# A change to a kernel

A Trainium2 kernel in raw Bass. Each change is traced through the code before it is run; then its result is given, and at the end why.

## The inputs

The reference program's inputs, by name, type and shape:

~~~text
x: float32 [128, 128, 256]
adj: float32 [128, 128, 128]
L0_gnn_W1: float32 [512, 256]
L0_gnn_b1: float32 [512]
L0_gnn_gamma: float32 [512]
L0_gnn_beta: float32 [512]
L0_gnn_W2: float32 [256, 512]
L0_gnn_b2: float32 [256]
L1_gnn_W: float32 [256, 256]
L1_gnn_a: float32 [512, 1]
L2_gnn_Wv: float32 [256, 256]
L2_gnn_bv: float32 [256]
L2_gnn_aw: float32 [512, 1]
L2_gnn_ab: float32 [1]
L2_gnn_Wk: float32 [3, 256, 256]
L2_gnn_bk: float32 [3, 256]
L3_gnn_W_qk: float32 [128, 256]
L3_gnn_W_v: float32 [256, 256]
~~~

## The kernel

This version passes the check below. Parts that the changes do not touch are left out, as marked.

~~~python
from contextlib import ExitStack
import concourse.bass as bass
from concourse import mybir
F32 = mybir.dt.float32
F32R = mybir.dt.float32r
ALU = mybir.AluOpType
ACT = mybir.ActivationFunctionType
AX_X = mybir.AxisListType.X
EPS_LN = 1e-5
EPS_SUM = 1e-12
SLOPE = 0.2
NEG_INF = -9.0e15
TINY = 1.2e-38
EMPTY = 1e-30
P = 128
class Round:
    def __init__(self, i, groups, G, steady=False):
        self.i, self.G, self.total, self.steady = i, G, groups * G, steady
# ... lines 19 to 29 left out
    def front(self, k):
        return self._value(self.i, k)
    def mid(self, k):
        return self._value(self.i - 1, k)
# ... lines 34 to 39 left out
def wait(eng, sem, value):
    if value is not None:
        eng.wait_ge(sem, value)
def gnn_stack(nc, x, adjT, w1T, w2T, cols, rows, l1_w, l2_wv, l2_wk, wvT, wqkT, out):
    N, C, D = x.shape
    DH = w1T.shape[1]
    KC = D // P
    HC = DH // P
    G = 4
# ... lines 49 to 52 left out
    assert C == P and G * C == 512 and GROUPS > FIRST_STEADY + 1
# ... lines 54 to 61 left out
    with ExitStack() as ctx:
        def sb(name, *shape):
            return ctx.enter_context(nc.sbuf_tensor(name, [P, *shape], F32))
# ... lines 65 to 68 left out
        ps = ctx.enter_context(nc.psum_tensor("ps", [P, 8, 512], F32))
# ... lines 70 to 75 left out
        w2s = split("w2", HC, D)
        cols_sb = sb("cols_sb", 3, HC)
# ... lines 78 to 85 left out
        adj_f = sb("adj_f", G, C)
        adj_m = sb("adj_m", G, C)
        adj_l = sb("adj_l", G, C)
        inc_T = sb("inc_T", G, C)
        cnt = sb("cnt", 2, G)
        binc_T = sb("binc_T", G, C + 1)
        pen = sb("pen", G, C)
        stats = sb("stats", 4, G, 6)
        mv = sb("mv", 4, G, 2)
        var_e = sb("var_e", 5, G)
        rs = sb("rs", 5, G)
        h0 = sb("h0", G, D)
        xb = sb("xb", G, D)
        res0 = sb("res0", G, D)
        deg = sb("deg", 3, G)
        s_sb = sb("s_sb", G, C)
        gt = sb("gt", G, C)
        nmr = sb("nmr", 2, G)
        yTs = split("yT", KC, G * C)
        hT = sb("hT", HC, G * C)
        hTs = split("hT", HC, G * C)
        hsq = sb("hsq", HC + 2, G * C)
        sq, hs = hsq[:, 0:HC, :], hsq[:, HC:HC + 2, :]
        hst = sb("hst", G)
        hmean = sb("hmean", 2, G)
        z = sb("z", G, D)
        x1 = sb("x1", G, D)
        h = sb("h", G, D)
        h1Ts = split("h1T", G, KC, C)
        wh12 = sb("wh12", G, 2)
# ... lines 116 to 122 stand in the diff
        el = sb("el", G, D)
        x2 = sb("x2", G, D)
        h2Ts = split("h2T", G, KC, C)
        p2 = sb("p2", G, D + 1)
        sij = sb("sij", G, 2)
        sjc = sb("sjc", 2, G)
        zb = sb("zb", G, C)
        alT = sb("alT", G, C)
        p1 = sb("p1", G, D)
        p0 = sb("p0", G, D)
        rsum = sb("rsum", 2, G)
        x3n = sb("x3n", G, D)
        x3 = sb("x3", G, D)
        h3Ts = split("h3T", G, KC, C)
        vqk = sb("vqk", G, D + 2 * ATT)
        qak = sb("qak", G, ATT)
        wrow = sb("wrow", G)
        wex = sb("wex", C)
        wsm = sb("wsm", 4)
        wn = sb("wn", G)
        wcol = sb("wcol", G)
# ... lines 144 to 149 left out
            return flat[:, at:at + n].rearrange(f"p ({dims}) -> p {dims}", **dict(zip(dims.split()[:-1], sizes)))
        raw_w1 = stage(x2, 0, "c n", KC, DH)
        raw_w2 = stage(x4, 0, "c n", HC, D)
        w2c = stage(x3, 0, "c n", HC, D)
        raw_l1 = stage(p1, 0, "c n", KC, D)
        raw_wv = stage(alT, 0, "c n", KC, D)
        raw_wk = stage(vqk, 0, "k c n", 3, KC, D)
        raw_l3 = stage(x3n, 0, "c n", KC, D + 2 * ATT)
        raw_rows = stage(p0, 0, "n", 4 * D)[0:1]
        raw_bv = stage(el, 0, "n", D)[0:1]
        raw_bk = stage(el, D, "n", D)[0:3]
        bv_rep = stage(zb, 0, "n", D)
        scrap = stage(zb, D, "n", D)
        names = """
        x_loaded adj_f_loaded adj_m_loaded adj_l_loaded stored
        rows_loaded cols_loaded w1_loaded w2_loaded b2_loaded l1_loaded wv_loaded wk_loaded l3_loaded
        consts_made pool_zero rows_used table_loaded w1_ready w2_scaled w2_bias w2_mean w2_centred w2_hi w2_ready
        weights_hi weights_lo q_scaled a_spread aw_spread dotted cols_hi cols_ready
        counted inv_b binc_ready pen_ready x_read
        st0 ag0 h0_ready var0 rs0_ready xb_ready
# ... lines 170 to 176 stand in the diff
        st3 ag3 h3_ready var3 rs3_ready h3T_ready h3T_copied h3T_lo vqk_ready vqk_copied ak_ready qak_ready w_ready
        wT_ready wmax_ready wex_ready wz_ready wn_ready wback_ready wcol_ready vw_ready x4_ready
        """.split()
        S = {n: sem(n) for n in names}
        def rounds(eng, body, first=None):
            if first:
                first(Round(-1, GROUPS, G))
            for i in range(FIRST_STEADY):
                body(Round(i, GROUPS, G))
            with eng.Fori(FIRST_STEADY, GROUPS - 1) as i:
                body(Round(i, GROUPS, G, steady=True))
            for i in range(GROUPS - 1, GROUPS + 3):
                body(Round(i, GROUPS, G))
        block = ctx.enter_context(nc.Block())
        def group(t, n):
            if isinstance(n, int):
                return t[n * G:(n + 1) * G].rearrange("g p d -> p g d")
            return t[bass.ds(n * G, G)].rearrange("g p d -> p g d")
        @block.sync
        def _(sp):
# ... lines 197 to 240 left out
        def _(pe):
# ... lines 242 to 245 left out
            def split_product(dst, lhsT, rhs, chunks, late, *lo_ready):
                high_passes(dst, lhsT, rhs, chunks, late)
                for sem_, value in lo_ready:
                    wait(pe, sem_, value)
                return low_pass(dst, lhsT, rhs, chunks, late)
            def high_passes(dst, lhsT, rhs, chunks, late):
                for a, b in ((0, 0), (late, 1 - late)):
                    for c in range(chunks):
                        pe.matmul(dst, lhsT(a, c), rhs(b, c), start=(a == b == c == 0), stop=False)
            def low_pass(dst, lhsT, rhs, chunks, late):
                for c in range(chunks):
                    last = pe.matmul(dst, lhsT(1 - late, c), rhs(late, c), start=False, stop=(c == chunks - 1))
                return last
            def row_sum(dst, col, rhs):
                product(dst, lambda c: col(c).broadcast_to((P, P)), rhs, HC).then_inc(S["w2_bias"], 1)
# ... lines 261 to 264 left out
            def first_mean(r):
                pe.wait_ge(S["w2_scaled"], HC)
                product(ps[:, 3, D:2 * D], lambda c: mean_w[:], lambda c: w2c[:, c, :],
                        HC).then_inc(S["w2_mean"], 1)
# ... lines 269 to 280 left out
            def next_s(r, b):
                wait(pe, S["x1_ready"], r.front(2 * b + 2))
                for g in (2 * b, 2 * b + 1):
                    pe.wait_ge(S["binc_ready"], r.next(g + 1))
                    product(ps[:, 4 + g // 2, (g % 2) * (C + 1):(g % 2 + 1) * (C + 1)],
# ... lines 286 to 288 left out
            def next_d(r):
                pe.wait_ge(S["deg_ready"], r.next(G))
                wait(pe, S["vb_ready"], r.mid(2))
                for g in range(G):
                    last = spread(ps[:, 0, g * C:(g + 1) * C], deg[:, 2, g:g + 1])
                last.then_inc(S["rd_spread"], G)
            def next_y(r, c):
                wait(pe, S["vb_ready"], r.mid(G))
                if c == 0:
                    wait(pe, S["q_ready"], r.front(G))
                else:
                    wait(pe, S["vqk_copied"], r.late(3))
                pe.wait_ge(S["gt_ready"], r.next(G))
                for g in range(G):
                    pe.wait_ge(S["h0_ready"], r.next(g + 1))
                    last = product(ps[:, 1 + c, g * C:(g + 1) * C], lambda k: h0[:, g, c * P:(c + 1) * P],
                                   lambda k: gt[:, g, :], 1)
                last.then_inc(S["yT_ready"], 2)
            U_BANKS = (5, 6, 7, 1)
            def front_w1(r, hc):
                if not r.steady and r.i == 0:
# ... lines 310 to 316 stand in the diff
                              lambda b, c: yTs[b][:, c, :], KC,
                              1, (S["yT_lo"], r.front(G))).then_inc(S["u_ready"], 1)
            def late_h3(r, b):
                wait(pe, S["p1_copied"], r.mid(2 * b + 2))
                if not r.has_mid and b == 1:
                    wait(pe, S["wcol_ready"], r.tail(G))
                if b == 0:
                    wait(pe, S["hT_ready"], r.front(G))
                transposes(S["h3_ready"], r.late, (1, 2), S["h3T_ready"], b)
            def mid_h2(r, b):
                pe.wait_ge(S["x2_ready"], r.mid(2 * b + 2))
                transposes(S["h2_ready"], r.mid, (0, 4), S["h2T_ready"], b)
            def front_h1(r, b):
                wait(pe, S["vqk_copied"], r.late(b + 1))
                wait(pe, S["hT_hi"], r.front(b + 2))
                transposes(S["h1_ready"], r.front, (6, 7), S["h1T_ready"], b)
            def transposes(h_ready, value, banks, ready, b):
                for g in (2 * b, 2 * b + 1):
                    pe.wait_ge(h_ready, value(g + 1))
                    for c in range(KC):
                        last = pe.transpose(ps[:, banks[b], ((g % 2) * KC + c) * P:((g % 2) * KC + c + 1) * P],
                                            h[:, g, c * P:(c + 1) * P], ident[:])
                    last.then_inc(ready, 1)
            def mid_p2(r, g):
# ... lines 341 to 346 left out
                else:
                    wait(pe, S["hT_hi"], r.front(g))
                split_product(ps[:, 4 + g, 0:D + 2], lambda a, c: h2Ts[a][:, g, c, :],
                              lambda b, c: wl2s[b][:, c, K2:K2 + D + 2], KC,
                              0, (S["h2T_lo"], r.mid(2 * (g // 2) + 2))).then_inc(S["p2_ready"], 1)
            def mid_p1(r, g):
                if not r.steady and r.i == 1:
                    pe.wait_ge(S["weights_lo"], 4)
                    pe.wait_ge(S["cols_ready"], 5)
                if g < 2:
                    wait(pe, S["hT_ready"], r.front(G))
                else:
                    wait(pe, S["wcol_ready"], r.tail(G))
                pe.wait_ge(S["h2T_copied"], r.mid(2 * (g // 2) + 2))
                split_product(ps[:, 1 + g // 2, (g % 2) * D:(g % 2 + 1) * D], lambda a, c: h2Ts[a][:, g, c, :],
                              lambda b, c: wl2s[b][:, c, K1:K1 + D], KC,
                              0, (S["h2T_lo"], r.mid(2 * (g // 2) + 2))).then_inc(S["p1_ready"], 1)
            def mid_b2(r):
                pe.wait_ge(S["sij_ready"], r.mid(G))
                pe.wait_ge(S["p2_copied"], r.mid(1))
                for g in range(G):
# ... lines 368 to 373 stand in the diff
                    pe.wait_ge(S["w2_ready"], 1)
                if b == 0:
                    wait(pe, S["wex_ready"], r.tail(G))
# ... lines 377 to 385 stand in the diff
                if g == 0:
                    wait(pe, S["h2T_lo"], r.mid(2))
                for k, t in enumerate((hs, sq)):
                    last = product(ps[:, 0, 2 * g + k:2 * g + k + 1], lambda c: t[:, 0, g * C:(g + 1) * C],
                                   lambda c: ones[:, 0:1], 1)
                last.then_inc(S["hsums_ready"], 1)
            def mid_ap(r, g):
                pe.wait_ge(S["al_ready"], r.mid(G))
                pe.wait_ge(S["p2_copied"], r.mid(g + 1))
                wait(pe, *((S["hvar_ready"], r.front(G)), (S["h3T_lo"], r.late(2)), (S["h3T_lo"], r.late(G)),
                           (S["z_ready"], r.front(2)))[g])
                if not r.has_late and 0 < g < 3:
                    wait(pe, S["p1_copied"], r.mid(2 * g))
                product(ps[:, g, 0:D + 1], lambda c: alT[:, g, :], lambda c: p2[:, g, :],
                        1).then_inc(S["ap_ready"], 1)
            VQK_BANKS = (6, 7, 2, 3)
            def late_vqk(r, g):
                if not r.steady and r.i == 2:
                    pe.wait_ge(S["weights_lo"], 5)
                if not r.has_mid and g == 2:
# ... lines 406 to 409 left out
                split_product(ps[:, VQK_BANKS[g], 0:D + 2 * ATT], lambda a, c: h3Ts[a][:, g, c, :],
# ... lines 411 to 422 left out
            def mid_p0(r, g):
                pe.wait_ge(S["z1_ready"], r.mid(3 + g // 2))
                split_product(ps[:, 2 + g // 2, (g % 2) * D:(g % 2 + 1) * D], lambda a, c: h2Ts[a][:, g, c, :],
                              lambda b, c: wl2s[b][:, c, K0:K0 + D], KC,
                              0, (S["h2T_lo"], r.mid(G))).then_inc(S["p0_ready"], 1)
            def front_wh(r, b):
                free = ((S["deg_ready"], r.next(G)), (S["deg_ready"], r.next(G)), (S["h1T_lo"], r.front(2)),
                        (S["h1T_lo"], r.front(G)))
                if not r.steady and r.i == 0:
                    pe.wait_ge(S["weights_lo"], 1)
                    pe.wait_ge(S["cols_ready"], 5)
                pe.wait_ge(S["h1T_copied"], r.front(2 * b + 2))
                parts = [(ps[:, 4 + g, 0:D + 2], lambda a, c, g=g: h1Ts[a][:, g, c, :],
                          lambda b, c: wl1s[b][:, c, :], KC, 0) for g in (2 * b, 2 * b + 1)]
                if b == 0:
                    for k in range(2):
                        wait(pe, *free[k])
                        high_passes(*parts[k])
                    pe.wait_ge(S["h1T_lo"], r.front(2))
                    for k in range(2):
                        low_pass(*parts[k]).then_inc(S["wh_ready"], 1)
                else:
                    for k in range(2):
                        wait(pe, *free[2 + k])
                        split_product(*parts[k], (S["h1T_lo"], r.front(G))).then_inc(S["wh_ready"], 1)
            def front_b1(r):
                pe.wait_ge(S["wh12_ready"], r.front(G))
                wait(pe, S["vb_ready"], r.mid(G))
                for g in range(G):
# ... lines 452 to 458 stand in the diff
                product(ps[:, 4 * (g // 2), (g % 2) * D:(g % 2 + 1) * D], lambda c: pT[:, g, :],
                        lambda c: wh[:, g, :], 1).then_inc(S["att_ready"], 1)
            def late_ak(r):
                pe.wait_ge(S["vqk_copied"], r.late(G))
                pe.wait_ge(S["adj_l_loaded"], r.loads(r.i - 2))
                for g in range(G):
                    last = product(ps[:, 3, g * ATT:(g + 1) * ATT], lambda c: adj_l[:, g, :],
                                   lambda c: vqk[:, g, D + ATT:D + 2 * ATT], 1)
                last.then_inc(S["ak_ready"], G)
            def tail_row(r):
                pe.wait_ge(S["w_ready"], r.tail(G))
                pe.transpose(ps[0:G, 3, 256:256 + C], wrow[:], ident[:]).then_inc(S["wT_ready"], G)
            def tail_turn(r):
                pe.wait_ge(S["wn_ready"], r.tail(G))
                wait(pe, S["yT_lo"], r.front(G))
                pe.transpose(ps[:, 2, 0:G], wex[0:G, :], ident[0:G, 0:G]).then_inc(S["wback_ready"], G)
            def body(r):
                if r.has_front:
                    front_w1(r, 0)
                    front_w1(r, 1)
                if r.has_tail:
                    tail_row(r)
                if r.has_front:
                    front_w1(r, 2)
                    front_w1(r, 3)
                if r.has_mid:
                    mid_h2(r, 0)
                    mid_h2(r, 1)
                if not r.steady and r.i == 0:
                    second_rows(r)
# ... lines 489 to 494 stand in the diff
                    tail_turn(r)
                if r.has_mid:
                    mid_p2(r, 0)
                    mid_p2(r, 1)
                    mid_p2(r, 2)
# ... lines 500 to 510 stand in the diff
                if r.has_late:
                    late_h3(r, 0)
                if r.has_front:
                    front_sums(r, 0)
                    front_sums(r, 1)
                    front_sums(r, 2)
                    front_sums(r, 3)
                if r.has_late:
                    late_h3(r, 1)
# ... lines 520 to 525 stand in the diff
                    mid_ap(r, 2)
                    mid_ap(r, 3)
                if r.has_front:
                    front_c2(r, 0)
                    front_c2(r, 1)
                    front_c2(r, 2)
                if r.has_late:
                    late_vqk(r, 1)
                if r.has_front:
                    front_c2(r, 3)
                if r.has_mid:
                    mid_az(r, 0)
                    mid_az(r, 1)
                    mid_p0(r, 0)
                    mid_p0(r, 1)
                if r.has_next:
                    next_s(r, 0)
                if r.has_mid:
                    mid_p0(r, 2)
                if r.has_next:
                    next_s(r, 1)
# ... lines 547 to 585 left out
        def _(act):
            def scaled(dst, src, scale):
                return act.activation(dst, src, ACT.Copy, scale=scale)
            def copy_vqk(r, g, b):
# ... lines 590 to 593 left out
                scaled(vqk[:, g, :], ps[:, b, 0:D + 2 * ATT], rs[:, 3, g:g + 1]).then_inc(S["vqk_copied"], 1)
# ... lines 595 to 599 left out
            def copy_u(r, hc):
                act.wait_ge(S["u_ready"], r.front(hc + 1))
                kinds = [(hT, "hT_ready"), (hTs[0], "hT_hi")]
                for dst, ready in kinds[::-1] if hc == HC - 1 else kinds:
                    act.activation(dst[:, hc, :], ps[:, U_BANKS[hc], :], ACT.Relu,
                                   bias=cols_sb[:, 0, hc:hc + 1]).then_inc(S[ready], 1)
            def tail_exp(r):
                act.wait_ge(S["wmax_ready"], r.tail(G))
                act.activation(wex[0:G, :], ps[0:G, 3, 256:256 + C], ACT.Exp, bias=wsm[0:G, 0:1],
                               accum_out=wsm[0:G, 1:2]).then_inc(S["wex_ready"], G)
# ... lines 610 to 612 left out
            def copy_h1T(r, b):
                act.wait_ge(S["h1T_ready"], r.front(2 * b + 2))
                act.activation(h1Ts[0][:, 2 * b:2 * b + 2], ps[:, 6 + b, :], ACT.Relu).then_inc(S["h1T_copied"], 2)
            def weigh(r, b):
# ... lines 617 to 619 left out
                for g in (2 * b, 2 * b + 1):
                    scaled(x4[:, g, :], vqk[:, g, 0:D], wcol[:, g:g + 1]).then_inc(S["vw_ready"], 1)
            def copy_p2(r, g):
                act.wait_ge(S["sij_ready"], r.mid(G))
                scaled(p2[:, g, 0:D], ps[:, 4 + g, 0:D], rs[:, 2, g:g + 1]).then_inc(S["p2_copied"], 1)
            def exp_edges(r, b):
                act.wait_ge(S["sjc_ready"], r.mid(G))
                act.wait_ge(S["b2_spread"], r.mid(G))
                for g in (2 * b, 2 * b + 1):
                    act.activation(zb[:, g, :], ps[:, 4, g * C:(g + 1) * C], ACT.Exp, bias=sjc[:, 1, g:g + 1],
                                   scale=SLOPE).then_inc(S["zb5_ready"], 1)
                for g in (2 * b, 2 * b + 1):
                    act.activation(ps[:, 4, g * C:(g + 1) * C], ps[:, 4, g * C:(g + 1) * C], ACT.Exp,
                                   bias=sjc[:, 0, g:g + 1]).then_inc(S["eb_ready"], 1)
            def keep_x3(r):
                wait(act, S["x4_ready"], r.tail(G))
                act.wait_ge(S["x3_ready"], r.late(G))
                act.activation(x3[:], x3n[:], ACT.Copy).then_inc(S["x3_moved"], G)
            def norm_x(r, b):
                act.wait_ge(S["nmr_ready"], r.next(G))
                wait(act, S["res0_ready"], r.front(G))
                for g in (2 * b, 2 * b + 1):
                    act.activation(h0[:, g, :], x_in[:, g, :], ACT.Relu, bias=nmr[:, 1, g:g + 1],
                                   scale=rs[:, 0, g:g + 1]).then_inc(S["h0_ready"], 1)
            def copy_s(r, b):
                act.wait_ge(S["s_ready"], r.next(2 * b + 2))
                act.activation(s_sb[:, 2 * b:2 * b + 2, :],
                               ps[:, 4 + b, 0:2 * (C + 1)].rearrange("p (g c) -> p g c", g=2)[:, :, 0:C],
                               ACT.Copy).then_inc(S["s_copied"], 2)
# ... lines 649 to 654 stand in the diff
                    act.activation(pT[:, g, :], pT[:, g, :], ACT.Exp, bias=qmax[:, g:g + 1],
                                   accum_out=zsum[:, g:g + 1]).then_inc(S["pT_ready"], 1)
            def elu_exp(r, b):
                act.wait_ge(S["ea_ready"], r.front(2 * b + 2))
                act.activation(ps[:, 4 * b, :], ps[:, 4 * b, :], ACT.Exp).then_inc(S["el_ready"], 2)
            def copy_h3T(r, b):
                act.wait_ge(S["h3T_ready"], r.late(2 * b + 2))
                act.activation(h3Ts[0][:, 2 * b:2 * b + 2], ps[:, 1 + b, :], ACT.Relu).then_inc(S["h3T_copied"], 2)
            def copy_yT(r, c):
                act.wait_ge(S["yT_ready"], r.next(2 * c + 2))
                act.activation(yTs[0][:, c, :], ps[:, 1 + c, :], ACT.Copy).then_inc(S["yT_copied"], 2)
            def copy_p1(r, b):
                act.wait_ge(S["rs2_ready"], r.mid(G))
                act.wait_ge(S["p1_ready"], r.mid(2 * b + 2))
                for g in (2 * b, 2 * b + 1):
                    scaled(p1[:, g, :], ps[:, 1 + b, (g % 2) * D:(g % 2 + 1) * D],
                           rs[:, 2, g:g + 1]).then_inc(S["p1_copied"], 1)
            def copy_p0(r, b):
                wait(act, S["x3_ready"], r.late(G))
                act.wait_ge(S["p0_ready"], r.mid(2 * b + 2))
                for g in (2 * b, 2 * b + 1):
                    scaled(p0[:, g, :], ps[:, 2 + b, (g % 2) * D:(g % 2 + 1) * D],
                           rs[:, 2, g:g + 1]).then_inc(S["p0_copied"], 1)
            def body(r):
# ... lines 679 to 714 left out
                if r.has_mid:
                    copy_p0(r, 0)
                if r.has_next:
                    copy_s(r, 0)
                if r.has_late:
                    copy_vqk(r, 1, 7)
                if r.has_next:
                    copy_s(r, 1)
                if r.has_front:
                    copy_h1T(r, 0)
                if r.has_mid:
                    copy_p0(r, 1)
                if r.has_front:
                    copy_h1T(r, 1)
                if r.has_next:
                    norm_x(r, 0)
                if r.has_late:
                    keep_x3(r)
                if r.has_next:
                    norm_x(r, 1)
# ... lines 735 to 740 stand in the diff
                if r.has_next:
                    copy_yT(r, 0)
                if r.has_front:
                    softmax(r, 1)
                if r.has_mid:
                    relu_p0(r)
                if r.has_next:
                    copy_yT(r, 1)
                if r.has_front:
                    elu_exp(r, 0)
                    elu_exp(r, 1)
            def w1_hi():
                act.wait_ge(S["w1_loaded"], 16)
                act.activation(w1s[0][:], raw_w1, ACT.Copy).then_inc(S["weights_hi"], 1)
            def l1_hi():
                act.wait_ge(S["l1_loaded"], 16)
                act.activation(wl1s[0][:, :, 0:D], raw_l1, ACT.Copy).then_inc(S["weights_hi"], 1)
            def wide_hi():
                act.wait_ge(S["wk_loaded"], 48)
                for k, at in enumerate((K2, K1, K0)):
# ... lines 761 to 763 left out
                scaled(raw_l3[:, :, D:D + ATT], raw_l3[:, :, D:D + ATT], float(ATT) ** -0.5).then_inc(S["q_scaled"], 1)
# ... lines 765 to 779 left out
        def _(pool):
            def rsqrt(layer, src, ready, value, mid, done):
                pool.wait_ge(ready, value)
                pool.tensor_scalar(var_e[:, layer, :], src, 0.0, EPS_LN, ALU.max, ALU.add).then_inc(mid, G)
                pool.wait_ge(mid, value)
                pool.tensor_tensor(rs[:, layer, :], var_e[:, layer, :], neg_half[:], ALU.pow).then_inc(done, G)
            def front_lo(r, hc):
                pool.wait_ge(S["hT_hi"], r.front(hc + 1))
                pool.wait_ge(S["hT_ready"], r.front(hc + 1))
                pool.tensor_tensor(hTs[1][:, hc, :], hT[:, hc, :], hTs[0][:, hc, :],
                                   ALU.subtract).then_inc(S["hT_lo"], 1)
            def add_squares(r, k):
                pool.wait_ge(S["sq_step"], r.front(2 * k + 2))
                pool.tensor_tensor(sq[:, 2 * k, :], sq[:, 2 * k, :], sq[:, 2 * k + 1, :],
                                   ALU.add).then_inc(S["sq_half"], G // 2)
            def join_squares(r):
                pool.wait_ge(S["sq_half"], r.front(G))
                pool.tensor_tensor(sq[:, 0, :], sq[:, 0, :], sq[:, 2, :], ALU.add).then_inc(S["sq_done"], G)
            def add_h(r, k):
                pool.wait_ge(S["hT_ready"], r.front(3 + k))
                pool.tensor_tensor(hs[:, k, :], hT[:, k, :], hT[:, 2 + k, :], ALU.add).then_inc(S["hs_half"], G // 2)
            def join_h(r):
                pool.wait_ge(S["hs_half"], r.front(G))
                pool.tensor_tensor(hs[:, 0, :], hs[:, 0, :], hs[:, 1, :], ALU.add).then_inc(S["hs_done"], G)
            def add_x4(r, b):
                s = slice(2 * b, 2 * b + 2)
                pool.wait_ge(S["vw_ready"], r.tail(2 * b + 2))
                pool.tensor_tensor(x4[:, s], x4[:, s], x3[:, s], ALU.add).then_inc(S["x4_ready"], 2)
            def shift_x(r):
                pool.tensor_scalar(nmr[:, 0, :], mv[:, 0, :, 0], -1.0, None, ALU.mult).then_inc(S["nm0"], G)
                pool.wait_ge(S["rs0_ready"], r.next(G))
                pool.wait_ge(S["nm0"], r.next(G))
                pool.tensor_tensor(nmr[:, 1, :], nmr[:, 0, :], rs[:, 0, :],
                                   ALU.mult).then_inc(S["nmr_ready"], G)
            def mask_edges(r):
                pool.wait_ge(S["adj_m_loaded"], r.loads(r.i - 1))
                pool.wait_ge(S["zb_ready"], r.mid(G))
                pool.tensor_tensor(alT[:], zb[:], adj_m[:], ALU.mult).then_inc(S["al_ready"], G)
            def add_xb(r, b):
                s = slice(2 * b, 2 * b + 2)
                pool.wait_ge(S["x_loaded"], r.loads(r.i + 1))
                pool.tensor_tensor(xb[:, s], x_in[:, s], b2m1[:].rearrange("p (a d) -> p a d", a=1)
                                   .broadcast_to((P, 2, D)), ALU.add).then_inc(S["xb_ready"], 2)
            def add_x3(r, b):
# ... lines 824 to 827 left out
                pool.tensor_tensor(x3n[:, s], p0[:, s], x2[:, s], ALU.add).then_inc(S["x3_ready"], 2)
            def add_res0(r, b):
# ... lines 830 to 832 left out
                pool.tensor_tensor(res0[:, s], xb[:, s], h0[:, s], ALU.add).then_inc(S["res0_ready"], 2)
            def add_bias(r, b):
                s = slice(2 * b, 2 * b + 2)
                pool.wait_ge(S["p0_copied"], r.mid(2 * b + 2))
                pool.tensor_tensor(p0[:, s, :], p0[:, s, :], bk[:].rearrange("p (a d) -> p a d", a=1)
                                   .broadcast_to((P, 2, D)), ALU.add).then_inc(S["p0b_ready"], 2)
# ... lines 839 to 848 left out
            def bias_row():
                pool.wait_ge(S["b2_loaded"], 16)
                pool.tensor_scalar(b2m1[:], b2m1[:], -1.0, None, ALU.add).then_inc(S["rows_used"], 1)
# ... lines 852 to 861 left out
            def body(r):
# ... lines 863 to 900 left out
                if r.has_front:
                    rsqrt(1, mv[:, 1, :, 1], S["ag1"], r.front(G), S["var1"], S["rs1_ready"])
# ... lines 903 to 916 left out
        def _(dve):
# ... lines 918 to 925 left out
            def first_scale():
                dve.wait_ge(S["cols_loaded"], 16)
                dve.wait_ge(S["w2_loaded"], 16)
                for c in range(HC):
                    dve.tensor_scalar(w2c[:, c, :], raw_w2[:, c, :], cols_sb[:, 1, c:c + 1], None,
                                      ALU.mult).then_inc(S["w2_scaled"], 1)
# ... lines 932 to 934 left out
            def first_centre():
                dve.wait_ge(S["w2_mean"], 1)
                for c in range(HC):
                    dve.tensor_tensor(w2c[:, c, :], w2c[:, c, :], ps[:, 3, D:2 * D],
                                      ALU.subtract).then_inc(S["w2_centred"], 1)
                dve.wait_ge(S["w2_centred"], HC)
                dve.tensor_copy(w2s[0][:], w2c).then_inc(S["w2_hi"], 1)
                dve.wait_ge(S["w2_hi"], 1)
                dve.tensor_tensor(w2s[1][:], w2c, w2s[0][:], ALU.subtract).then_inc(S["w2_ready"], 1)
            step = [0]
            def dot(dst, a, b):
                dve.tensor_tensor_reduce(scrap, a, b, 1.0, 0.0, ALU.mult, ALU.add, dst).then_inc(S["dotted"], 1)
# ... lines 947 to 954 left out
            def second_dots():
# ... lines 956 to 962 left out
                dve.wait_ge(S["w2_centred"], HC + 1)
# ... lines 964 to 971 left out
                dve.tensor_tensor(c0[:, 2:3], c0[:, 2:3], c0[:, 1:2], ALU.add).then_inc(S["cols_hi"], 1)
# ... lines 973 to 977 left out
                dve.tensor_tensor(c0[:, 3:4], c0[:, 3:4], c0[:, 2:3], ALU.add).then_inc(S["cols_ready"], 1)
                dve.wait_ge(S["cols_ready"], 4)
                dve.memset(c0[:, 4:5], 0.0).then_inc(S["cols_ready"], 1)
            def first_low(r, hc):
                dve.wait_ge(S["hT_hi"], r.front(hc + 1))
                dve.wait_ge(S["hT_ready"], r.front(hc + 1))
                low(hTs, (slice(None), hc), hT[:, hc, :]).then_inc(S["hT_lo"], 1)
# ... lines 985 to 1002 left out
            def centred(layer, src, dst, value, st, ag, done, before=None):
                def tail(g):
                    dve.wait_ge(ag, value(g + 1))
                    dve.tensor_scalar(dst[:, g, :], src[:, g, :], mv[:, layer, g, 0:1], None, ALU.subtract, ALU.add,
                                      accum_out=unread[:, layer, g:g + 1]).then_inc(done, 1)
                moments(layer, src, value, st, ag, before, tail)
            def next_count(r):
                dve.wait_ge(S["adj_f_loaded"], r.loads(r.i + 1))
                for g in range(G):
                    dve.tensor_scalar(inc_T[:, g, :], adj_f[:, g, :], 0.0, EMPTY, ALU.not_equal, ALU.add,
                                      accum_out=cnt[:, 0, g:g + 1]).then_inc(S["counted"], 1)
                dve.tensor_reduce(binc_T[:, :, C:C + 1], adj_f[:, :, 0:1], AX_X, ALU.max).then_inc(S["x_read"], G)
# ... lines 1015 to 1017 left out
            def next_binc(r):
                dve.wait_ge(S["inv_b"], r.next(G))
                dve.wait_ge(S["x_read"], r.next(G))
                for g in range(G):
                    dve.tensor_scalar(binc_T[:, g, 0:C], inc_T[:, g, :], cnt[:, 1, g:g + 1], None, ALU.mult, ALU.add,
                                      accum_out=unread[:, 0, g:g + 1]).then_inc(S["binc_ready"], 1)
# ... lines 1024 to 1026 left out
            def next_penalty(r):
                dve.wait_ge(S["adj_f_loaded"], r.loads(r.i + 1))
                dve.tensor_scalar(pen[:], adj_f[:], 0.5, NEG_INF, ALU.is_le, ALU.mult).then_inc(S["pen_ready"], G)
            def degrees():
                return ps[:, 4:6, 0:2 * (C + 1)].rearrange("p b (g c) -> p b g c", g=2)[:, :, :, C]
# ... lines 1032 to 1038 left out
            def degree_masked(r):
                dve.wait_ge(S["deg_b"], r.next(G))
                dve.scalar_tensor_tensor(deg[:, 2, :].rearrange("p (b g) -> p b g", b=2), degrees(), 0.0,
                                         deg[:, 1, :].rearrange("p (b g) -> p b g", b=2), ALU.is_gt,
                                         ALU.mult).then_inc(S["deg_ready"], G)
            def next_gt(r):
                dve.wait_ge(S["s_copied"], r.next(G))
                dve.wait_ge(S["rd_spread"], r.next(G))
                dve.tensor_tensor(gt[:], ps[:, 0, :].rearrange("p (g c) -> p g c", g=G), s_sb[:],
                                  ALU.mult).then_inc(S["gt_ready"], G)
            def elu_low(r, b):
                s = slice(2 * b, 2 * b + 2)
                dve.wait_ge(S["att_ready"], r.mid(2 * b + 2))
                dve.scalar_tensor_tensor(el[:, s, :], ps[:, 4 * b, :].rearrange("p (g d) -> p g d", g=2), 0.0,
                                         x1[:, s, :], ALU.max, ALU.add).then_inc(S["ea_ready"], 2)
            def elu_high(r, b):
# ... lines 1055 to 1057 left out
                dve.scalar_tensor_tensor(x2[:, s, :], ps[:, 4 * b, :].rearrange("p (g d) -> p g d", g=2), 1.0,
                                         el[:, s, :], ALU.min, ALU.add).then_inc(S["x2_ready"], 2)
            def mid_columns(r):
                dve.wait_ge(S["rs2_ready"], r.mid(G))
                dve.wait_ge(S["p2_ready"], r.mid(G))
                dve.tensor_tensor(sij[:], ps[:, 4:8, D:D + 2], rs[:, 2, :].rearrange("p (g a) -> p g a", a=1)
                                  .broadcast_to((P, G, 2)), ALU.mult).then_inc(S["sij_ready"], G)
                dve.wait_ge(S["sij_ready"], r.mid(G))
                dve.tensor_scalar(sjc[:, 0, :], sij[:, :, 0], c0[:, 3:4], None, ALU.add, ALU.add,
                                  accum_out=unread[:, 4, 0:1]).then_inc(S["sjc_a"], G)
                dve.wait_ge(S["sjc_a"], r.mid(G))
                dve.tensor_scalar(sjc[:, 1, :], sjc[:, 0, :], SLOPE, None, ALU.mult, ALU.add,
                                  accum_out=unread[:, 4, 1:2]).then_inc(S["sjc_ready"], G)
# ... lines 1071 to 1075 left out
            def z1_scale(r):
                dve.wait_ge(S["ap_ready"], r.mid(G))
                dve.tensor_scalar(rsum[:, 0, :], ps[:, 0:G, D], EPS_SUM, None, ALU.add).then_inc(S["rsum_a"], G)
                dve.wait_ge(S["rsum_a"], r.mid(G))
                dve.reciprocal(rsum[:, 1, :], rsum[:, 0, :]).then_inc(S["rsum_ready"], G)
            def mid_z1(r, g):
                dve.wait_ge(S["rsum_ready"], r.mid(G))
                dve.wait_ge(S["p1_copied"], r.mid(g + 1))
                dve.scalar_tensor_tensor(p1[:, g, :], ps[:, g, 0:D], rsum[:, 1, g:g + 1], p1[:, g, :], ALU.mult,
                                         ALU.add).then_inc(S["z1_ready"], 1)
            def front_variance(r):
                sums = ps[:, 0, 0:2 * G].rearrange("p (g k) -> p g k", k=2)
                dve.wait_ge(S["hsums_ready"], r.front(G))
                dve.tensor_scalar(hst[:], sums[:, :, 0], 1.0 / DH, None, ALU.mult).then_inc(S["hst_ready"], G)
                dve.wait_ge(S["hst_ready"], r.front(G))
                dve.scalar_tensor_tensor(hmean[:, 0, :], sums[:, :, 0], 1.0 / DH, hst[:], ALU.mult,
                                         ALU.mult).then_inc(S["hm_a"], G)
                dve.wait_ge(S["hm_a"], r.front(G))
                dve.scalar_tensor_tensor(hmean[:, 1, :], sums[:, :, 1], 1.0 / DH, hmean[:, 0, :], ALU.mult,
                                         ALU.subtract).then_inc(S["hvar_ready"], G)
            def front_z(r, b):
                dve.wait_ge(S["rsh_ready"], r.front(G))
                for g in (2 * b, 2 * b + 1):
                    dve.wait_ge(S["zr_ready"], r.front(2 * (g // 2) + 2))
                    dve.scalar_tensor_tensor(z[:, g, :], ps[:, (3, 5)[g // 2], (g % 2) * D:(g % 2 + 1) * D],
                                             rs[:, 4, g:g + 1], bw[:], ALU.mult, ALU.add).then_inc(S["z_ready"], 1)
            def front_ln1(r):
                wait(dve, S["h3T_ready"], r.late(G))
                def residual(g):
                    if g % 2 == 0:
                        dve.wait_ge(S["res0_ready"], r.front(g + 2))
                        dve.wait_ge(S["c2_ready"], r.front(g + 2))
                        dve.tensor_tensor(x1[:, g:g + 2, :], ps[:, 4 + g // 2, :].rearrange("p (g d) -> p g d", g=2),
                                          res0[:, g:g + 2, :], ALU.add).then_inc(S["x1_ready"], 2)
                        dve.wait_ge(S["x1_ready"], r.front(g + 2))
                centred(1, x1, h, r.front, S["st1"], S["ag1"], S["h1_ready"], residual)
            def mid_vb(r, b):
                for g in (2 * b, 2 * b + 1):
                    dve.wait_ge(S["p0b_ready"], r.mid(2 * (g // 2) + 2))
                    dve.wait_ge(S["az_ready"], r.mid(2 * (g // 2) + 2))
                    dve.scalar_tensor_tensor(p0[:, g, :], ps[:, g // 2, (g % 2) * D:(g % 2 + 1) * D],
                                             rsum[:, 1, g:g + 1], p0[:, g, :], ALU.mult,
                                             ALU.add).then_inc(S["vb_ready"], 1)
            def front_logits(r, b):
                dve.wait_ge(S["b1_spread"], r.front(G))
                dve.wait_ge(S["wh12_ready"], r.front(G))
                for g in (2 * b, 2 * b + 1):
                    dve.scalar_tensor_tensor(q[:, g, :], ps[:, 1, g * C:(g + 1) * C], wh12[:, g, 1:2], pen[:, g, :],
                                             ALU.add, ALU.add).then_inc(S["q_ready"], 1)
            def front_leaky(r, b):
                s = slice(2 * b, 2 * b + 2)
                dve.wait_ge(S["q_ready"], r.front(2 * b + 2))
                dve.scalar_tensor_tensor(pT[:, s, :], q[:, s, :], SLOPE, q[:, s, :], ALU.mult,
                                         ALU.max).then_inc(S["lz"], 2)
            def front_max(r, b):
                s = slice(2 * b, 2 * b + 2)
                dve.wait_ge(S["lz"], r.front(2 * b + 2))
                dve.tensor_reduce(qmax[:, s], pT[:, s, :], AX_X, ALU.max, negate=True).then_inc(S["lr_ready"], 2)
            def front_columns(r):
                dve.wait_ge(S["rs1_ready"], r.front(G))
                dve.wait_ge(S["wh_ready"], r.front(G))
                dve.tensor_tensor(wh12[:], ps[:, 4:8, D:D + 2], rs[:, 1, :].rearrange("p (g a) -> p g a", a=1)
                                  .broadcast_to((P, G, 2)), ALU.mult).then_inc(S["wh12_ready"], G)
            def front_inverse(r, b):
# ... lines 1140 to 1150 stand in the diff
                                  vqk[:, :, D:D + ATT], ALU.mult).then_inc(S["qak_ready"], G)
            def tail_sum(r):
                dve.wait_ge(S["qak_ready"], r.tail(G))
                dve.tensor_reduce(wrow[:], qak[:], AX_X, ALU.add).then_inc(S["w_ready"], G)
            def tail_max(r):
                dve.wait_ge(S["wT_ready"], r.tail(G))
                dve.tensor_reduce(wsm[0:G, 0:1], ps[0:G, 3, 256:256 + C], AX_X, ALU.max,
                                  negate=True).then_inc(S["wmax_ready"], G)
            def tail_out(r):
                dve.wait_ge(S["wback_ready"], r.tail(G))
                dve.tensor_copy(wcol[:], ps[:, 2, 0:G]).then_inc(S["wcol_ready"], G)
            SPLIT_PAIR = "p (g c n) -> p g c n"
            def pair(b):
                return slice(None), slice(2 * b, 2 * b + 2)
            def mid_low(r, b):
                dve.wait_ge(S["h2T_copied"], r.mid(2 * b + 2))
                low_of_relu(h2Ts, pair(b), ps[:, 4 * b, :].rearrange(SPLIT_PAIR, c=KC, g=2)).then_inc(S["h2T_lo"], 2)
            def front_low(r, b):
                dve.wait_ge(S["h1T_copied"], r.front(2 * b + 2))
                low_of_relu(h1Ts, pair(b), ps[:, 6 + b, :].rearrange(SPLIT_PAIR, c=KC, g=2)).then_inc(S["h1T_lo"], 2)
            def tail_norm(r):
# ... lines 1172 to 1174 left out
                dve.tensor_scalar(wex[0:G, :], wex[0:G, :], wsm[0:G, 2:3], None, ALU.mult, ALU.add,
                                  accum_out=wsm[0:G, 3:4]).then_inc(S["wn_ready"], G)
            def mid_ln2(r):
                dve.wait_ge(S["x2_ready"], r.mid(G))
                dve.wait_ge(S["h1T_ready"], r.mid(G))
# ... lines 1180 to 1187 left out
            def body(r):
# ... lines 1189 to 1251 left out
                    degree_inverse(r)
                    degree_masked(r)
                if r.has_front:
                    front_low(r, 0)
                    front_low(r, 1)
                if r.has_mid:
                    mid_vb(r, 0)
                    mid_vb(r, 1)
                if r.has_front:
                    front_columns(r)
                if r.has_next:
                    next_gt(r)
                if r.has_front:
                    front_logits(r, 0)
                    front_logits(r, 1)
                    front_leaky(r, 0)
                    front_max(r, 0)
                    front_leaky(r, 1)
                if r.has_next:
                    next_penalty(r)
# ... lines 1272 to 1283 stand in the diff
                next_moments(r)
                next_binc(r)
                first_scale()
                degree_bounds(r)
                degree_inverse(r)
                degree_masked(r)
                next_gt(r)
                next_penalty(r)
                w1_low()
                y_low(r.next(2), 0)
                y_low(r.next(G), 1)
                first_centre()
            rounds(dve, body, first)
def kernel(**inputs):
    import numpy as _np
    import concourse.bacc as _bacc
    from concourse import mybir as _mybir
    from concourse.bass_utils import run_bass_kernel_spmd as _run
    a = {k: _np.asarray(v) for k, v in inputs.items()}
    def column(v):
        return v.reshape(-1, P).T
# ... lines 1305 to 1328 left out
~~~

## The check

Each version is built for the chip and then run in the instruction-level simulator with its race detector on. The run must end, and the outputs must be finite and agree with the reference within bounds. A version can fail by a data race, a semaphore race, a deadlock, NaN or inf, wrong values, a read of memory that it has not written, or a refusal by the build. The simulator fills memory that was never written with NaN and refuses most reads of bytes that still belong to an earlier tile.

## Change 1, to the kernel above

~~~diff
--- before.py
+++ after.py
@@ -116,7 +116,7 @@
         q = sb("q", G, C)
         qmax = sb("qmax", G)
         pT = sb("pT", G, C)
-        unread = sb("unread", 5, G)
+        unread = sb("unread", 6, G)
         zsum = sb("zsum", G)
         rz = sb("rz", G)
         wh = sb("wh", G, D)
@@ -170,7 +170,7 @@
         s_ready s_copied deg_a deg_b deg_ready rd_spread gt_ready nm0 nmr_ready filled res0_ready
         yT_ready yT_copied yT_lo u_ready hT_ready hT_hi hT_lo sq_step sq_half sq_done hs_half hs_done hsums_ready zr_ready hst_ready hm_a hvar_ready vare_h rsh_ready z_ready
         c2_ready x1_ready st1 ag1 h1_ready var1 rs1_ready
-        h1T_ready h1T_copied h1T_lo wh_ready wh12_ready b1_spread q_ready lz lr_ready pT_ready rz_ready whs_ready
+        h1T_ready h1T_copied h1T_lo wh_ready wh_kept wh12_ready b1_spread q_ready lz lr_ready pT_ready rz_ready pT_scaled
         att_ready el_ready ea_ready x2_ready
         st2 ag2 h2_ready var2 rs2_ready h2T_ready h2T_copied h2T_lo p2_ready p2_copied sij_ready sjc_a sjc_ready b2_spread zb_ready zb5_ready eb_ready al_ready
         p1_ready p1_copied ap_ready rsum_a rsum_ready z1_ready p0_ready p0_copied p0b_ready az_ready vb_ready relu_ready x3_ready x3_moved
@@ -310,7 +310,7 @@
                     pe.wait_ge(S["w1_ready"], 1)
                 pe.wait_ge(S["yT_copied"], r.front(G))
                 if hc < 3:
-                    wait(pe, S["whs_ready"], r.mid(hc + 2))
+                    wait(pe, S["wh_kept"], r.mid(hc + 2))
                 else:
                     wait(pe, S["yT_lo"], r.front(2))
                 split_product(ps[:, U_BANKS[hc], :], lambda a, c: w1s[a][:, c, hc * P:(hc + 1) * P],
@@ -368,6 +368,9 @@
                     last = spread(ps[:, 4, g * C:(g + 1) * C], sij[:, g, 1:2])
                 last.then_inc(S["b2_spread"], G)
             Z_BANKS = (3, 5)
+            def z_product(g):
+                return (ps[:, Z_BANKS[g // 2], (g % 2) * D:(g % 2 + 1) * D],
+                        lambda a, c: hTs[a][:, c, g * C:(g + 1) * C], lambda b, c: w2s[b][:, c, :], HC, 0)
             def front_w2(r, g):
                 b = g // 2
                 if not r.steady and r.i == 0:
@@ -377,9 +380,10 @@
                 else:
                     wait(pe, S["p2_copied"], r.mid(2))
                 pe.wait_ge(S["hT_hi"], r.front(G))
-                split_product(ps[:, Z_BANKS[b], (g % 2) * D:(g % 2 + 1) * D],
-                              lambda a, c: hTs[a][:, c, g * C:(g + 1) * C], lambda b, c: w2s[b][:, c, :], HC,
-                              0, (S["hT_lo"], r.front(G))).then_inc(S["zr_ready"], 1)
+                high_passes(*z_product(g))
+            def front_w2_low(r, g):
+                pe.wait_ge(S["hT_lo"], r.front(G))
+                low_pass(*z_product(g)).then_inc(S["zr_ready"], 1)
             def front_sums(r, g):
                 pe.wait_ge(S["hs_done"], r.front(G))
                 pe.wait_ge(S["sq_done"], r.front(G))
@@ -452,7 +456,8 @@
                     last = spread(ps[:, 1, g * C:(g + 1) * C], wh12[:, g, 0:1])
                 last.then_inc(S["b1_spread"], G)
             def front_att(r, g):
-                pe.wait_ge(S["whs_ready"], r.front(g + 1))
+                pe.wait_ge(S["wh_kept"], r.front(g + 1))
+                pe.wait_ge(S["pT_scaled"], r.front(g + 1))
                 if g < 2:
                     wait(pe, S["gt_ready"], r.next(G))
                     wait(pe, S["vb_ready"], r.mid(2))
@@ -489,6 +494,7 @@
                     first_weights(r)
                 if r.has_front:
                     front_w2(r, 0)
+                    front_w2_low(r, 0)
                 if r.has_mid:
                     mid_p1(r, 0)
                 if r.has_tail:
@@ -500,11 +506,13 @@
                     mid_p2(r, 3)
                 if r.has_front:
                     front_w2(r, 1)
+                    front_w2_low(r, 1)
                 if r.has_mid:
                     mid_p1(r, 1)
                     mid_b2(r)
                 if r.has_front:
                     front_w2(r, 2)
+                    front_w2_low(r, 2)
                 if r.has_mid:
                     mid_p1(r, 2)
                     mid_p1(r, 3)
@@ -520,6 +528,7 @@
                     late_vqk(r, 0)
                 if r.has_front:
                     front_w2(r, 3)
+                    front_w2_low(r, 3)
                 if r.has_mid:
                     mid_ap(r, 0)
                     mid_ap(r, 1)
@@ -649,6 +658,10 @@
             def relu_p0(r):
                 act.wait_ge(S["vb_ready"], r.mid(G))
                 act.activation(p0[:], p0[:], ACT.Relu).then_inc(S["relu_ready"], G)
+            def keep_wh(r, g):
+                wait(act, S["att_ready"], r.mid(g + 1))
+                act.wait_ge(S["wh12_ready"], r.front(G))
+                scaled(wh[:, g, :], ps[:, 4 + g, 0:D], rs[:, 1, g:g + 1]).then_inc(S["wh_kept"], 1)
             def softmax(r, b):
                 act.wait_ge(S["lr_ready"], r.front(2 * b + 2))
                 for g in (2 * b, 2 * b + 1):
@@ -735,6 +748,10 @@
                 if r.has_late:
                     copy_vqk(r, 2, 2)
                 if r.has_front:
+                    keep_wh(r, 0)
+                    keep_wh(r, 1)
+                    keep_wh(r, 2)
+                    keep_wh(r, 3)
                     softmax(r, 0)
                 if r.has_late:
                     copy_vqk(r, 3, 3)
@@ -1140,11 +1157,11 @@
                 s = slice(2 * b, 2 * b + 2)
                 dve.wait_ge(S["pT_ready"], r.front(2 * b + 2))
                 dve.reciprocal(rz[:, s], zsum[:, s]).then_inc(S["rz_ready"], 2)
-            def front_values(r, b):
+            def front_scale(r, b):
                 dve.wait_ge(S["rz_ready"], r.front(2 * b + 2))
                 for g in (2 * b, 2 * b + 1):
-                    dve.tensor_scalar(wh[:, g, :], ps[:, 4 + g, 0:D], rz[:, g:g + 1], rs[:, 1, g:g + 1], ALU.mult,
-                                      ALU.mult).then_inc(S["whs_ready"], 1)
+                    dve.tensor_scalar(pT[:, g, :], pT[:, g, :], rz[:, g:g + 1], None, ALU.mult, ALU.add,
+                                      accum_out=unread[:, 5, g:g + 1]).then_inc(S["pT_scaled"], 1)
             def tail_weights(r):
                 dve.wait_ge(S["ak_ready"], r.tail(G))
                 dve.tensor_tensor(qak[:], ps[:, 3, 0:G * ATT].rearrange("p (g d) -> p g d", g=G),
@@ -1272,12 +1289,12 @@
                 if r.has_front:
                     front_max(r, 1)
                     front_inverse(r, 0)
-                    front_values(r, 0)
+                    front_scale(r, 0)
                 if r.has_next:
                     y_low(r.next(2), 0)
                 if r.has_front:
                     front_inverse(r, 1)
-                    front_values(r, 1)
+                    front_scale(r, 1)
             def first(r):
                 next_count(r)
                 next_inverse(r)
~~~

### Trace

1. The hunks, in the diff's order.
- `unread` grows from `[5, G]` to `[6, G]`, 16 more bytes per partition.
- Names: `whs_ready` goes, `wh_kept` and `pT_scaled` come.
- `front_w1`, hc 0 to 2 (banks 5, 6, 7): the wait moves from `whs_ready` to `wh_kept`, same value.
- `front_w2` (banks 3, 5) is split into `high_passes` and a new `front_w2_low`.
- `front_att` (banks 0, 4) waits on both new semaphores.
- PE body: each `front_w2(r, g)` is followed at once by `front_w2_low(r, g)`, in four places.
- ACT gains `keep_wh`: PSUM banks 4 to 7 into `wh`, scaled by `rs[:, 1]`.
- ACT body: four `keep_wh` calls before `softmax(r, 0)`.
- DVE: `front_values` (wrote `wh`) becomes `front_scale` (`pT` in place, `unread[:, 5]`).
- DVE body: the call names change, the places stay.

2. `unread`. `accum_out=unread[:, 5, g:g + 1]` uses row 5, which exists with 6 rows. The printed literal rows are 0 and 4; `centred` uses its layer number, and `mv` has only 4 layers, so row 5 has one writer, DVE. Nothing printed reads it.

3. Names. Every `S["wh_kept"]` and `S["pT_scaled"]` finds an entry. No printed line still uses `whs_ready`. ACT alone increments `wh_kept`, four times per front round; DVE alone increments `pT_scaled`, four times. PE alone waits on both. Exactly one more semaphore is used.

4. The split of `front_w2`. `z_product(g)` returns five items, dst, lhsT, rhs, HC, 0, which match `(dst, lhsT, rhs, chunks, late)` of both helpers. For HC = 4 the sequence is hi·hi with c = 0 to 3 (start on the first), the passes with (a, b) = (0, 1), the wait for `hT_lo`, then `lhsT(1)` with `rhs(0)`, stop on the last. The old `split_product` does the same in that order.
Could another group now open in bank 3 or 5 between them? Each call pair is adjacent in the body, so nothing is interleaved. For g = 0 and g = 1 in bank 3, group 0 is finished before the start of group 1 clears the bank's bits. The generated stream is unchanged.

5. Arithmetic. `softmax` accumulates `zsum` over the free dim of `pT[:, g, :]`, so `rz[:, g]` is per partition. `front_att` takes `lhsT` as `pT[:, g, :]` and `rhs` as `wh[:, g, :]`, contracting over that partition. The sum over p of (pT·rz)·(ps·rs) equals the sum of pT·(ps·rz·rs). Only rounding differs. The accumulation of `zsum` finishes before the scaling, since `pT_ready` comes with the same ACTIVATE.

6. Legality of the new operands. `keep_wh` is an ACT Copy from PSUM with a `[P, 1]` scale in SBUF; `copy_p2` has the same operand kinds, and the Trainium skill (ScalarE: Activation LUTs) allows a pointer scale. `front_scale` is a DVE `tensor_scalar` with one pointer scalar, None, `ALU.mult, ALU.add` and `accum_out`, all fp32 in SBUF; input and output share one pattern exactly, so there is no partial overlap.

7. `keep_wh`, first trip (round 0). `att_ready` of `r.mid` names round -1. The definition of `_value` is left out, but `wait` skips None and `front_w1` uses the same form at round 0. Then `act.wait_ge(S["wh12_ready"], 4)`. Who wrote the operands? DVE `front_columns` waits `rs1_ready` and `wh_ready` at G, then increments `wh12_ready`. Hence both `rs[:, 1]` and all four PSUM products are complete, and DVE's own read of columns D:D+2 in banks 4 to 7 is complete too. No bank collision arises there.

8. `keep_wh`, middle trip (round 5). `att_ready` at 4·5 + g + 1, counted from round 0 as 20 increments per five rounds: `r.mid(g+1)` is 4·4 + g + 1 = 17 to 20, the matmul of round 4 that read `wh[:, g]`. The increment is on the matmul itself, so the overwrite of `wh` waits for the read.

9. PSUM reads of ACT against later PE writes.
- Bank 4: `front_att(2)` writes it after `wh_kept` at 3, so `keep_wh(0)` has read it. `front_att(0)` and `(1)` go to bank 0.
- Bank 5: the next round's `front_w1(0)` waits `r.mid(2)`, `keep_wh(1)` done.
- Banks 6 and 7: `r.mid(3)` and `r.mid(4)` likewise.
- A drain round has no `front_w1`. PE nevertheless passed `front_att(3)`'s wait for `wh_kept` at 4 in the last front round, and its waits stand in one instruction stream; `mid_p2` comes after it.
Could PE touch banks 4 to 7 between `front_wh` and `front_att`? `front_b1` uses bank 1, `next_y` banks 1 and 2. The calls' order in lines 547-585 is left out, but the printed waits place `front_b1` after `wh12_ready`, and the diff moves none of them.

10. `pT`. DVE's `front_inverse(b)` waits `pT_ready` at 2b+2, then `rz_ready` guards the scale, so ACT's write of both g is complete before DVE rewrites them. PE waits `pT_scaled` at g + 1 before reading.
Can the next round's `front_leaky` overwrite `pT` too early? It needs `q_ready`, which needs `b1_spread`; PE issues that after the previous round's `front_att`, and matmuls complete in order. `elu_low` closes it too: DVE waits `att_ready` at `r.mid(2b+2)`, and its `x2` feeds the mid chain up to `mid_vb`, which stands before `front_logits` in the printed body. So all four reads are complete, and the rewrites in `front_scale` and its `unread` writes too.

11. `rs[:, 1]` has a new reader, ACT. The next Pool `rsqrt(1, ...)` waits `ag1` of its round. That comes after `x1_ready`, which waits `c2_ready` from PE, and PE issued `front_c2` after `front_att(3)` of the round before had met `wh_kept` at 4. The read precedes the overwrite.

12. Lost ordering. `whs_ready` also told PE that DVE had passed `rz_ready`; `wh_kept` comes earlier. Does anything rest on that? `front_w1` follows the previous round's `front_att`, which still waits `pT_scaled` at 4, so PE learns the same.

13. Deadlock. `keep_wh` adds to ACT, before `softmax(0)`, waits on `wh12_ready` and the previous `att_ready`. `softmax(0)` already waits `lr_ready`, behind `front_logits`, which waits `wh12_ready`. For `att_ready`, ACT's `elu_exp` at the end of the previous round waited `ea_ready`, which DVE raises only after `att_ready`. Both waits are therefore no later than what ACT waits for anyway. `front_wh` needs `h1T_copied`, and ACT's `copy_h1T` stands earlier. `front_scale(0)` needs only `softmax(0)`, and `copy_yT(0)` follows it as earlier. No cycle forms.

14. Weighing. No fault was found. The riskiest new access is ACT's read of banks 4 to 7 and its write of `wh`; it is closed by `act.wait_ge(S["wh12_ready"], r.front(G))` and `wait(act, S["att_ready"], r.mid(g + 1))` before, and by `pe.wait_ge(S["wh_kept"], r.front(g + 1))` after. What remains are the left-out lines, none of which the diff touches. The forecast is a pass.

Verdict before the run: it passes the check (chance of passing: 91 in 100).

### Result

The version passed the check.

## Why change 1 passed

A near version failed with a data race:

~~~text
PsumBankConflict: PSUM bank conflict (core 0): DVE READ(ps) and the earlier Activation READ(ps) both use PSUM bank 4, partitions 0-31, and nothing orders them: the earlier instruction is Activation instruction #36 and engine DVE is only synchronized with Activation instructions through #31.
Prior Instruction I-2991 : ACT Activation wait:S[wh_ready]>=1 out=[dt.float32@wh_set:[[1024, 128], [1, 256]]] in=[dt.float32@ps_set+2048:[[4096, 128], [1, 256]], 0, dt.float32@rs_set+4:[[20, 128], [1, 1]], 0] func=ActivationFunctionType.Copy  update:S[wh_kept]++1
[cut]
~~~

From that version to this one:

~~~diff
--- before.py
+++ after.py
@@ -661,6 +661,5 @@
             def keep_wh(r, g):
                 wait(act, S["att_ready"], r.mid(g + 1))
-                act.wait_ge(S["rs1_ready"], r.front(G))
-                act.wait_ge(S["wh_ready"], r.front(g + 1))
+                act.wait_ge(S["wh12_ready"], r.front(G))
                 scaled(wh[:, g, :], ps[:, 4 + g, 0:D], rs[:, 1, g:g + 1]).then_inc(S["wh_kept"], 1)
             def softmax(r, b):
~~~

The most easily broken place is `keep_wh`. It moves the read `ps[:, 4 + g, 0:D]` to ACT, while DVE's `front_columns` reads `ps[:, 4:8, D:D+2]` in the same four banks. The columns are disjoint, but the Trainium skill (PSUM) makes bank × quadrant the unit and counts ScalarE and VectorE reads against each other as a collision. The message applies the same rule, so the two agree.

`act.wait_ge(S["wh12_ready"], r.front(G))` settles it: `front_columns` increments that semaphore when it completes, so its read is over. It also covers the operands, because `front_columns` itself waits for `rs1_ready` and `wh_ready` at G.

The near version waited for those two directly. They show only that the producers are done and say nothing of DVE's read. Its message names an ACT Copy waiting on `S[wh_ready]>=1`, reading bank 4 (g = 0) and updating `wh_kept`, against a DVE read of bank 4 that is synchronized only through Activation instruction #31, not #36. The DVE instruction is cut off; it is likely `front_columns`.

Before the change, `front_values` read these banks on DVE itself, so no second engine was involved. The near version on a chip: not run.

The trace in hindsight. The forecast was right. Step 7 decided it: `wh12_ready` also shows that "DVE's own read of columns D:D+2 in banks 4 to 7 is complete too", the ordering the near version lacked.

One slip, in step 8: "`att_ready` at 4·5 + g + 1". For round 5, `r.mid` names round 4, so the value is 4·4 + g + 1, 17 to 20, as the same step then says.

Steps 7 and 8 rest on the left-out `_value`; steps 9 and 11 partly on the PE call order in left-out lines. In the simulator the pass settles the doubts of steps 9, 10, 11 and 13 on bank reuse, `pT` reuse, `rs[:, 1]` and deadlock.

To carry over. When a PSUM read moves to another engine, check that waits order it against every other engine's read of the same bank and quadrant, disjoint columns included, and not only after the matmul that filled the bank.
